# A change to a kernel

A Trainium2 kernel in Tile for eight cores. Each change is traced through the code before it is run; then its result is given, and at the end why.

## The reference

~~~python
import numpy as np
import jax
import jax.numpy as jnp
def _softmax(x, axis=-1):
    return jax.nn.softmax(x, axis=axis)
def _gelu(x):
    return jax.nn.gelu(x, approximate=True)
def _silu(x):
    return jax.nn.silu(x)
def _sigmoid(x):
    return jax.nn.sigmoid(x)
def _layernorm(x, axis=-1, eps=1e-05):
    m = jnp.mean(x, axis=axis, keepdims=True)
    v = jnp.var(x, axis=axis, keepdims=True)
    return (x - m) / jnp.sqrt(v + eps)
def _scatter_add(tgt, idx, src, axis=0):
    return tgt.at[idx].add(src)
def _segment_sum(src, seg, n):
    return jax.ops.segment_sum(src, seg, n)
kernel_name = 'mk_macaron_d1_jaxref_r4_0c7779'
def setup_float32(seed: int=0):
    np.random.seed(seed)
    _w = jnp.asarray
    def _L0_attn_setup():
        import math
        import jax, jax.numpy as jnp
        import numpy as np
        D_MODEL = 256
        N_HEADS = 16
        D_K = D_MODEL // N_HEADS
        D_C = 64
        B, S = (2, 512)
        key = jax.random.key(0)
        ks = jax.random.split(key, 7)
        sd = lambda fan_in: 1.0 / math.sqrt(fan_in)
        return {'x': jax.random.normal(ks[0], (B, S, D_MODEL), dtype=jnp.float32), 'W_dq': jax.random.uniform(ks[1], (D_MODEL, D_C), minval=-sd(D_MODEL), maxval=sd(D_MODEL), dtype=jnp.float32), 'W_uq': jax.random.uniform(ks[2], (D_C, N_HEADS * D_K), minval=-sd(D_C), maxval=sd(D_C), dtype=jnp.float32), 'W_dkv': jax.random.uniform(ks[3], (D_MODEL, D_C), minval=-sd(D_MODEL), maxval=sd(D_MODEL), dtype=jnp.float32), 'W_uk': jax.random.uniform(ks[4], (D_C, N_HEADS * D_K), minval=-sd(D_C), maxval=sd(D_C), dtype=jnp.float32), 'W_uv': jax.random.uniform(ks[5], (D_C, N_HEADS * D_K), minval=-sd(D_C), maxval=sd(D_C), dtype=jnp.float32), 'W_o': jax.random.uniform(ks[6], (N_HEADS * D_K, D_MODEL), minval=-sd(N_HEADS * D_K), maxval=sd(N_HEADS * D_K), dtype=jnp.float32)}
    _L0_attn_in = _L0_attn_setup()
    def _L0_ffn_setup():
        import jax, jax.numpy as jnp
        import numpy as np
        E = 8
        K = 2
        S = 1
        THRESHOLD = 0.7
        NORM_TOPK = True
        H = 256
        F = 256
        B, SEQ = (2, 256)
        key = jax.random.key(0)
        k1, k2, k3, k4, k5 = jax.random.split(key, 5)
        hidden_states = jax.random.normal(k1, (B, SEQ, H), jnp.float32)
        gate_weight = jax.random.normal(k2, (E, H), jnp.float32) * 0.02
        gate_up_proj = jax.random.normal(k3, (E, 2 * F, H), jnp.float32) * 0.02
        down_proj = jax.random.normal(k4, (E, H, F), jnp.float32) * 0.02
        sim = jax.random.uniform(k5, (E, E), jnp.float32)
        sim = (sim + sim.T) / 2.0
        sim = sim.at[jnp.arange(E), jnp.arange(E)].set(1.0)
        return {'hidden_states': hidden_states, 'gate_weight': gate_weight, 'gate_up_proj': gate_up_proj, 'down_proj': down_proj, 'similarity_matrix': sim}
    _L0_ffn_in = _L0_ffn_setup()
    _d = {'L0_attn_x': _L0_attn_in['x'], 'L0_attn_W_dq': _L0_attn_in['W_dq'], 'L0_attn_W_uq': _L0_attn_in['W_uq'], 'L0_attn_W_dkv': _L0_attn_in['W_dkv'], 'L0_attn_W_uk': _L0_attn_in['W_uk'], 'L0_attn_W_uv': _L0_attn_in['W_uv'], 'L0_attn_W_o': _L0_attn_in['W_o'], 'L0_ffn_gate_weight': _L0_ffn_in['gate_weight'], 'L0_ffn_gate_up_proj': _L0_ffn_in['gate_up_proj'], 'L0_ffn_down_proj': _L0_ffn_in['down_proj'], 'L0_ffn_similarity_matrix': _L0_ffn_in['similarity_matrix']}
    _x0 = _d['L0_attn_x']
    _d['L0_attn_x'] = jax.random.normal(jax.random.fold_in(jax.random.key(0), 1), (4, 1024, 256), dtype=_x0.dtype)
    del _x0
    return _d
def reference_float32(L0_attn_x, L0_attn_W_dq, L0_attn_W_uq, L0_attn_W_dkv, L0_attn_W_uk, L0_attn_W_uv, L0_attn_W_o, L0_ffn_gate_weight, L0_ffn_gate_up_proj, L0_ffn_down_proj, L0_ffn_similarity_matrix):
    def _L0_attn_ref(x, W_dq, W_uq, W_dkv, W_uk, W_uv, W_o):
        import math
        import jax, jax.numpy as jnp
        import numpy as np
        D_MODEL = 256
        N_HEADS = 16
        D_K = D_MODEL // N_HEADS
        D_C = 64
        B, S = (2, 512)
        Bx, Sx, _ = x.shape
        c_q = x @ W_dq
        Q = (c_q @ W_uq).reshape(Bx, Sx, N_HEADS, D_K)
        c_kv = x @ W_dkv
        K = (c_kv @ W_uk).reshape(Bx, Sx, N_HEADS, D_K)
        V = (c_kv @ W_uv).reshape(Bx, Sx, N_HEADS, D_K)
        scores = jnp.einsum('bqhd,bkhd->bhqk', Q, K) / math.sqrt(D_K)
        causal = jnp.tril(jnp.ones((Sx, Sx), dtype=bool))
        scores = jnp.where(causal, scores, -jnp.inf)
        attn = jax.nn.softmax(scores, axis=-1)
        out = jnp.einsum('bhqk,bkhd->bqhd', attn, V).reshape(Bx, Sx, N_HEADS * D_K)
        return out @ W_o
    def _L0_ffn_ref(hidden_states, gate_weight, gate_up_proj, down_proj, similarity_matrix):
        import jax, jax.numpy as jnp
        import numpy as np
        E = 8
        K = 2
        S = 1
        THRESHOLD = 0.7
        NORM_TOPK = True
        H = 256
        F = 256
        B, SEQ = (2, 256)
        b, s, h = hidden_states.shape
        x = hidden_states.reshape(-1, h)
        N = x.shape[0]
        logits = x @ gate_weight.T
        probs = jax.nn.softmax(logits.astype(jnp.float32), axis=-1)
        top_w, top_i = jax.lax.top_k(probs, K)
        if NORM_TOPK:
            top_w = top_w / jnp.clip(jnp.sum(top_w, -1, keepdims=True), 1e-12)
        primary_mask = jnp.zeros((E,), bool).at[top_i[:, :S].reshape(-1)].set(True)
        sim = jnp.where(primary_mask[None, :], similarity_matrix.astype(jnp.float32), -jnp.inf)
        best_j = jnp.argmax(sim, axis=-1)
        best_sim = jnp.max(sim, axis=-1)
        ids = jnp.arange(E)
        expert_map = jnp.where(~primary_mask & (best_sim >= THRESHOLD), best_j, ids)
        rerouted = expert_map[top_i]
        rows = jnp.arange(N)[:, None]
        dense = jnp.zeros((N, E), top_w.dtype).at[rows, rerouted].add(top_w)
        fw, fi = jax.lax.top_k(dense, K)
        combine = jnp.zeros((N, E), fw.dtype).at[rows, fi].add(jnp.where(fw > 0, fw, 0.0))
        gu = jnp.einsum('nh,efh->enf', x, gate_up_proj)
        g, u = jnp.split(gu, 2, axis=-1)
        hmid = jax.nn.silu(g) * u
        y = jnp.einsum('enf,ehf->enh', hmid, down_proj)
        out = jnp.einsum('ne,enh->nh', combine, y)
        return out.reshape(b, s, h)
    x = L0_attn_x
    x = x + 0.5 * _L0_ffn_ref(_layernorm(x, axis=-1), L0_ffn_gate_weight, L0_ffn_gate_up_proj, L0_ffn_down_proj, L0_ffn_similarity_matrix)
    x = x + _L0_attn_ref(_layernorm(x, axis=-1), L0_attn_W_dq, L0_attn_W_uq, L0_attn_W_dkv, L0_attn_W_uk, L0_attn_W_uv, L0_attn_W_o)
    x = x + 0.5 * _L0_ffn_ref(_layernorm(x, axis=-1), L0_ffn_gate_weight, L0_ffn_gate_up_proj, L0_ffn_down_proj, L0_ffn_similarity_matrix)
    return x
_drawn_inputs = setup_float32
def setup_float32(seed=0):
    import zlib
    import numpy as np
    out = dict(_drawn_inputs(seed))
    spreads = {}
    factors = {'L0_attn_W_dq': 8.0,
     'L0_attn_W_uq': 8.0,
     'L0_attn_W_dkv': 3.416,
     'L0_attn_W_uk': 8.0,
     'L0_attn_W_uv': 3.472,
     'L0_attn_W_o': 3.519,
     'L0_ffn_gate_weight': 5.39,
     'L0_ffn_gate_up_proj': 4.695,
     'L0_ffn_down_proj': 4.695}
    for name, (base, spread) in spreads.items():
        noise = np.random.default_rng([zlib.crc32(name.encode()), seed]).standard_normal(out[name].shape)
        drawn = base * np.exp(spread * noise) if base else spread * noise
        out[name] = jnp.asarray(drawn.astype(out[name].dtype))
    for name, factor in factors.items():
        out[name] = (out[name] * factor).astype(out[name].dtype)
    return out
def setup_inputs():
    return {k: jnp.asarray(v).astype(jnp.bfloat16) for k, v in setup_float32(0).items()}
def reference(**inputs):
    out = reference_float32(**{k: v.astype(jnp.float32) for k, v in inputs.items()})
    return jax.tree.map(lambda v: v.astype(jnp.bfloat16), out)
~~~

## The kernel

This version passes the check below.

~~~python
from collections import deque
import numpy as np
import concourse.bass as bass
from concourse import mybir
F16 = mybir.dt.float16
BF = mybir.dt.bfloat16
F32 = mybir.dt.float32
U32 = mybir.dt.uint32
ALU = mybir.AluOpType
ACT = mybir.ActivationFunctionType
AX = mybir.AxisListType
GROUPS = [list(range(8))]
BIG = 60000.0
def input_shard_spec():
    return {"L0_attn_x": (("core_a", "core_b"), None, None)}
class K:
    pass
def load_consts(k):
    nc, cp = k.nc, k.cp
    pid = nc.partition_id()
    k.par = pid % 2
    k.bat = pid // 2
    x = k.ins["L0_attn_x"]
    k.x = cp.tile([128, 4, 256], BF, name="x")
    xv = x[0].rearrange("(t a p q) d -> p a q t d", t=4, a=2, p=2, q=64)
    nc.sync.dma_start(out=k.x[0:64], in_=xv[bass.ds(k.par, 1), 0].squeeze(0))
    nc.scalar.dma_start(out=k.x[64:128], in_=xv[bass.ds(k.par, 1), 1].squeeze(0))
    cst = np.zeros((128, 681), np.float16)
    cst[:, 0:128] = np.eye(128)
    cst[:, 256:264] = np.arange(8)
    cst[16::32, 264] = 1.0
    for q in range(64):
        cst[q, 265 + q : 521 : 64] = 1.0
    for p in range(128):
        cst[p, 521 + 32 * (p // 32) + 16] = 1.0
        cst[p, 649 + p % 32] = 1.0
    cc = cp.tile([128, 681], F16, name="cst")
    nc.sync.dma_start(out=cc[:], in_=nc.inline_tensor(cst, name="c_cst")[:, :])
    k.id16 = cc[:, 0:128]
    k.sel = cc[:, 265:521]
    k.bm = cc[:, 521:649]
    k.seln = cc[:, 649:681]
    k.idb = cp.tile([128, 128], BF, name="idb")
    nc.vector.tensor_copy(k.idb[:], k.id16)
    k.mhalf = cp.tile([128, 4], F32, name="mhalf")
    nc.vector.memset(k.mhalf[:], -0.5)
    warm = cp.tile([128, 4], F32, name="warm")
    nc.scalar.activation(warm[:], k.mhalf[:], ACT.Silu)
    k.Vaug = cp.tile([128, 8, 16, 17], F16, name="Vaug")
    nc.vector.memset(k.Vaug[:, :, :, 16:17], 1.0)
    k.P = []
    for Tp in range(2):
        p = cp.tile([128, 2, 8, 4, 128], F16, name=f"P{Tp}")
        nc.vector.memset(p[:, :, 0, :, 0:64], 0.0)
        k.P.append(p)
    k.Qa = []
    for i in range(2):
        q = cp.tile([128, 4, 4, 4, 32], F16, name=f"Qa{i}")
        nc.gpsimd.memset(q[:], 0.0)
        k.Qa.append(q)
    k.Qb = []
    for i in range(2):
        q = cp.tile([128, 2, 4, 128], F16, name=f"Qb{i}")
        nc.vector.memset(q[:], 0.0)
        k.Qb.append(q)
    k.Wuk = cp.tile([64, 16, 32], BF, name="Wukp")
    k.Wuq = cp.tile([128, 16, 32], BF, name="Wuqp")
    nc.vector.memset(k.Wuk[:], 0.0)
    nc.vector.memset(k.Wuq[:], 0.0)
    k.zero = cp.tile([128, 512], F16, name="zero")
    nc.vector.memset(k.zero[:], 0.0)
    g, d = k.ins["L0_ffn_gate_up_proj"], k.ins["L0_ffn_down_proj"]
    gw = cp.tile([8, 256], BF, name="gw")
    nc.scalar.dma_start(out=gw[:], in_=k.ins["L0_ffn_gate_weight"][:, :])
    k.wg, k.wdn = [], []
    for e in range(0, 8, 2):
        wn = k.wp.tile([128, 2, 4, 256], BF, tag="wng", name="wng", bufs=4)
        nc.sync.dma_start(out=wn[:], in_=g[e : e + 2].rearrange("e (t p) h -> p e t h", p=128))
        k.wg += [wn[:, 0], wn[:, 1]]
    for e in range(0, 8, 4):
        wn = k.wp.tile([128, 4, 2, 256], BF, name="wnd", bufs=2)
        nc.sync.dma_start(out=wn[:], in_=d[e : e + 4].rearrange("e (t p) f -> p e t f", p=128))
        k.wdn += [wn[:, i] for i in range(4)]
    k.sim = cp.tile([8, 8], BF, name="sim")
    nc.sync.dma_start(out=k.sim[:], in_=k.ins["L0_ffn_similarity_matrix"][:, :])
    k.gw = gw
    k.wgT = cp.tile([128, 8, 2, 512], BF, name="wgT")
    k.wdT = cp.tile([128, 8, 2, 256], BF, name="wdT")
    k.cc = cc
    k.id32 = cp.tile([8, 8], F32, name="id32")
    nc.vector.tensor_copy(k.id32[:], k.id16[0:8, 0:8])
    k.iota8 = cp.tile([128, 8], F32, name="iota8")
    nc.vector.tensor_copy(k.iota8[:], cc[:, 256:264])
    k.kbias = cp.tile([128, 1], F32, name="kbias")
    nc.vector.tensor_copy(k.kbias[:], cc[:, 264:265])
    k.ones = cp.tile([128, 16], F16, name="ones")
    nc.vector.memset(k.ones[:], 1.0)
def gate_T(k):
    nc, cp = k.nc, k.cp
    mean = cp.tile([8, 1], F32, name="gmean")
    nc.vector.tensor_reduce(mean[:], k.gw[:], axis=AX.X, op=ALU.add)
    nc.vector.tensor_scalar(mean[:], mean[:], 1.0 / 256, None, ALU.mult)
    gc = cp.tile([8, 256], F32, name="gc")
    nc.vector.tensor_scalar(gc[:], k.gw[:], mean[:], None, ALU.subtract)
    gh = cp.tile([8, 2, 256], F16, name="gh")
    nc.vector.tensor_copy(gh[:, 0], gc[:])
    nc.vector.tensor_tensor(gh[:, 1], gc[:], gh[:, 0], ALU.subtract)
    k.gT = cp.tile([128, 2, 2, 8], F16, name="gT")
    gp = k.sm.tile([128, 2, 2, 8], F16, tag="sm", name="gp")
    for i in range(2):
        for hk in range(2):
            nc.tensor.transpose(gp[:, i, hk], gh[:, i, 128 * hk : 128 * hk + 128], k.id16[0:8, 0:8])
    nc.vector.tensor_copy(k.gT[:], gp[:])
def attn_consts(k):
    nc, cp = k.nc, k.cp
    m = np.zeros((2, 128, 1152), np.float16)
    q, kk = np.arange(64)[:, None], np.arange(128)[None, :]
    for p in range(2):
        one = np.where(kk > 64 * p + q, -BIG, 0.0).astype(np.float16)
        for h in range(2):
            m[p, :, 512 * h + 384 : 512 * h + 512] = np.tile(one[32 * h : 32 * h + 32], (4, 1))
        m[p, :, 1024:1152] = np.tile(one, (2, 1))
    mk = cp.tile([128, 1152], F16, name="mask")
    mt = nc.inline_tensor(m, name="c_mask")
    nc.sync.dma_start(out=mk[:], in_=mt[bass.ds(k.par, 1), :, :].squeeze(0))
    k.mrow = [mk[:, 512 * h : 512 * h + 512] for h in range(2)]
    k.maskq = mk[:, 1024:1152]
    k.Wd = cp.tile([128, 2, 128], BF, name="Wdc")
    nc.gpsimd.dma_start(out=k.Wd[:, :, 0:64], in_=k.ins["L0_attn_W_dkv"].rearrange("(t p) c -> p t c", p=128))
    nc.gpsimd.dma_start(out=k.Wd[:, :, 64:128], in_=k.ins["L0_attn_W_dq"].rearrange("(t p) c -> p t c", p=128))
    wuk = cp.tile([64, 256], BF, name="wuk")
    wuq = cp.tile([128, 256], BF, name="wuq")
    k.wuv = cp.tile([64, 256], BF, name="wuv")
    nc.sync.dma_start(out=wuk[:], in_=k.ins["L0_attn_W_uk"][:, :])
    nc.sync.dma_start(out=wuq[64:128, :], in_=k.ins["L0_attn_W_uq"][:, :])
    nc.sync.dma_start(out=k.wuv[:], in_=k.ins["L0_attn_W_uv"][:, :])
    k.wo = cp.tile([128, 2, 256], BF, name="wo")
    nc.sync.dma_start(out=k.wo[:], in_=k.ins["L0_attn_W_o"].rearrange("(t p) c -> p t c", p=128))
    nc.gpsimd.tensor_copy(k.Wuk[:, :, 0:16], wuk.rearrange("p (h d) -> p h d", d=16))
    nc.gpsimd.tensor_scalar(
        k.Wuq[64:128, :, 0:16], wuq[64:128, :].rearrange("p (h d) -> p h d", d=16), 0.25, 1.0, ALU.mult, ALU.mult
    )
def transpose_expert(k, e):
    nc = k.nc
    pg = k.mm.tile([128, 2, 512], BF, tag="mm", name="pg")
    for hk in range(2):
        for t in range(4):
            nc.tensor.transpose(pg[:, hk, 128 * t : 128 * t + 128], k.wg[e][:, t, 128 * hk : 128 * hk + 128], k.idb[:])
    if e % 3 == 2:
        nc.vector.tensor_copy(k.wgT[:, e], pg[:])
    else:
        nc.scalar.copy(k.wgT[:, e], pg[:])
def transpose_down(k, e):
    nc = k.nc
    pd = k.mm.tile([128, 2, 2, 256], BF, tag="mm", name="pd")
    for i in range(2):
        for fk in range(2):
            for t in range(2):
                nc.tensor.transpose(
                    pd[:, i, fk, 128 * t : 128 * t + 128], k.wdn[e + i][:, t, 128 * fk : 128 * fk + 128], k.idb[:]
                )
    nc.vector.tensor_copy(k.wdT[:, e : e + 2], pd[:])
class LN:
    def __init__(self, k, src, ts):
        nc, wp = k.nc, k.wp
        self.k = k
        mv = wp.tile([128, 2, 2], F32, name="mv", bufs=2)
        for i, t in enumerate(ts):
            st = wp.tile([128, 6], F32, name="st", bufs=2)
            nc.vector.bn_stats(st[:], src[:, t])
            nc.vector.bn_aggr(mv[:, i], st[:])
        rs = self.rs = wp.tile([128, 2], F32, name="rs", bufs=2)
        ve = wp.tile([128, 2], F32, name="ve", bufs=2)
        nc.vector.tensor_scalar(ve[:], mv[:, :, 1], 1e-5, None, ALU.add)
        nc.gpsimd.tensor_tensor(rs[:], ve[:], k.mhalf[:, 0:2], ALU.pow)
        self.xh = wp.tile([128, 2, 256], F16, name="xh", bufs=2)
        for i, t in enumerate(ts):
            nc.vector.tensor_scalar(
                self.xh[:, i], src[:, t], mv[:, i, 0:1], rs[:, i : i + 1], ALU.subtract, ALU.mult
            )
    def high(self):
        self.hi = transposed(self.k, self.xh, F16, "hT")
        return self
def transposed(k, xh, dt, name, bufs=2):
    nc = k.nc
    pt = k.sm.tile([128, 2, 256], dt, tag="sm", name="lnpt")
    xT = k.wp.tile([128, 2, 256], dt, name=name, bufs=bufs)
    for hk in range(2):
        for t in range(2):
            nc.tensor.transpose(
                pt[:, hk, 128 * t : 128 * t + 128],
                xh[:, t, 128 * hk : 128 * hk + 128],
                k.id16 if dt == F16 else k.idb[:],
            )
    nc.vector.tensor_copy(xT[:], pt[:])
    return xT
class Route:
    def __init__(self, k, src, ts, c, W, oh):
        self.k, self.src, self.ts, self.c, self.W, self.oh = k, src, ts, c, W, oh
    def split(self):
        k, nc, wp = self.k, self.k.nc, self.k.wp
        if self.src.dtype == BF:
            return
        t0, t1 = self.ts
        assert t1 > t0
        pair = self.src[:, t0 : t1 + 1 : t1 - t0]
        self.hl = wp.tile([128, 2, 2, 256], F16, name="hl", bufs=1)
        nc.gpsimd.tensor_copy(self.hl[:, 0], pair)
        nc.gpsimd.tensor_tensor(self.hl[:, 1], pair, self.hl[:, 0], ALU.subtract)
    def turn(self):
        k = self.k
        if self.src.dtype == BF:
            t0, t1 = self.ts
            self.xT = [transposed(k, self.src[:, t0 : t1 + 1 : t1 - t0], BF, "rT")]
        else:
            self.xT = [transposed(k, self.hl[:, i], F16, "rT") for i in range(2)]
    def choose(self):
        k, nc, wp, c, oh = self.k, self.k.nc, self.k.wp, self.c, self.oh
        lg = k.sm.tile([128, 2, 8], F32, tag="sm", name="lg")
        terms = [(x, i) for x in self.xT for i in range(2)]
        for t in range(2):
            n = 0
            for xT, i in terms:
                for hk in range(2):
                    nc.tensor.matmul(
                        lg[:, t],
                        lhsT=xT[:, hk, 128 * t : 128 * t + 128],
                        rhs=k.gT[:, i, hk],
                        start=n == 0,
                        stop=n == 2 * len(terms) - 1,
                    )
                    n += 1
        ls = wp.tile([128, 2, 8], F32, name="ls", bufs=2)
        nc.vector.tensor_copy(ls[:], lg[:])
        mx = self.mx = wp.tile([128, 2, 8], F32, name="mx8", bufs=2)
        ix = wp.tile([128, 2, 8], U32, name="ix8", bufs=2)
        for t in range(2):
            nc.vector.max(mx[:, t], ls[:, t])
        for t in range(2):
            nc.vector.max_index(ix[:, t], mx[:, t], ls[:, t])
        ixf = self.ixf = wp.tile([128, 2, 2], F32, name="ixf", bufs=2)
        nc.vector.tensor_copy(ixf[:], ix[:, :, 0:2])
        self.io = k.iota8.unsqueeze(1).to_broadcast([128, 2, 8])
        nc.vector.tensor_tensor(
            oh[:, 2 * c : 2 * c + 2], self.io, ixf[:, :, 0:1].to_broadcast([128, 2, 8]), ALU.is_equal
        )
    def weigh(self, rs, WT):
        k, nc, wp, c = self.k, self.k.nc, self.k.wp, self.c
        df = wp.tile([128, 2], F32, name="df", bufs=2)
        nc.gpsimd.tensor_tensor(df[:], self.mx[:, :, 1], self.mx[:, :, 0], ALU.subtract)
        nc.gpsimd.tensor_tensor(df[:], df[:], rs[:], ALU.mult)
        th = wp.tile([128, 2], F32, name="rth", bufs=2)
        nc.scalar.activation(th[:], df[:], ACT.Tanh, scale=0.5)
        oh2 = wp.tile([128, 2, 8], F32, name="oh2", bufs=2)
        nc.vector.tensor_tensor(oh2[:], self.io, self.ixf[:, :, 1:2].to_broadcast([128, 2, 8]), ALU.is_equal)
        w12 = wp.tile([128, 2, 2], F32, name="w12", bufs=2)
        nc.gpsimd.tensor_scalar(w12[:, :, 0], th[:], -1.0, 1.0, ALU.mult, ALU.add)
        nc.gpsimd.tensor_scalar(w12[:, :, 1], th[:], 1.0, None, ALU.add)
        dn = wp.tile([128, 2], F32, name="dn", bufs=2)
        nc.gpsimd.tensor_tensor(dn[:], w12[:, :, 0], w12[:, :, 1], ALU.add)
        nc.gpsimd.tensor_scalar(dn[:], dn[:], 1e-12, None, ALU.max)
        nc.vector.reciprocal(dn[:], dn[:])
        nc.gpsimd.tensor_tensor(w12[:], w12[:], dn.unsqueeze(2).to_broadcast([128, 2, 2]), ALU.mult)
        nc.gpsimd.tensor_tensor(oh2[:], oh2[:], w12[:, :, 1:2].to_broadcast([128, 2, 8]), ALU.mult)
        wa = wp.tile([128, 2, 8], F32, name="wa", bufs=2)
        nc.gpsimd.tensor_tensor(
            wa[:], self.oh[:, 2 * c : 2 * c + 2], w12[:, :, 0:1].to_broadcast([128, 2, 8]), ALU.mult
        )
        nc.gpsimd.tensor_tensor(self.W[:, 2 * c : 2 * c + 2], wa[:], oh2[:], ALU.add)
        pw = k.sm.tile([8, 2, 128], F16, tag="sm", name="pw")
        for t in range(2):
            nc.tensor.transpose(pw[:, t], self.W[:, 2 * c + t], k.id16)
        nc.vector.tensor_copy(WT[:, 256 * c : 256 * c + 256], pw.rearrange("p t q -> p (t q)"))
def primary_exchange(k, oh, name):
    nc, wp = k.nc, k.wp
    pc = k.sm.tile([16, 4, 8], F32, tag="sm", name="pc")
    nc.tensor.matmul(pc[:], lhsT=k.ones[:], rhs=oh[:], start=True, stop=True)
    cnt = wp.tile([16, 8], F32, name=name + "cnt")
    nc.vector.tensor_reduce(cnt[:], pc.rearrange("p t e -> p e t"), axis=AX.X, op=ALU.add)
    allc = wp.tile([16, 8, 8], F32, name=name + "allc")
    with k.tc.collective(replica_groups=GROUPS, shared_outs=[allc[:]], sems=1) as cc:
        inc = cc.remote_dma_broadcast_einops(allc[:], cnt[:], remote_sem=cc.sems[0], repeat="R p f -> S p R f")
        cc.wait_inc(cc.sems[0], inc, acquire=[allc[:]])
    tot = wp.tile([8, 8], F32, name=name + "tot")
    nc.vector.tensor_reduce(tot[:], allc[0:8].rearrange("p r e -> p e r"), axis=AX.X, op=ALU.add)
    prim = wp.tile([8, 8], F32, name=name + "prim")
    nc.gpsimd.tensor_scalar(prim[:], tot[:], 0.5, None, ALU.is_gt)
    pen = wp.tile([8, 8], F32, name=name + "pen")
    nc.gpsimd.tensor_scalar(pen[:], prim[:], -1.0, 1e30, ALU.add, ALU.mult)
    sm = wp.tile([8, 8], F32, name=name + "sm")
    nc.gpsimd.tensor_tensor(sm[:], k.sim[:], prim[:], ALU.mult)
    nc.gpsimd.tensor_tensor(sm[:], sm[:], pen[:], ALU.add)
    bm = wp.tile([8, 8], F32, name=name + "bm")
    bi = wp.tile([8, 8], U32, name=name + "bi")
    nc.vector.max(bm[:], sm[:])
    nc.vector.max_index(bi[:], bm[:], sm[:])
    bj = wp.tile([8, 1], F32, name=name + "bj")
    nc.gpsimd.tensor_copy(bj[:], bi[:, 0:1])
    pself = wp.tile([8, 8], F32, name=name + "pself")
    nc.gpsimd.tensor_tensor(pself[:], prim[:], k.id32[:], ALU.mult)
    own = wp.tile([8, 1], F32, name=name + "own")
    nc.vector.tensor_reduce(own[:], pself[:], axis=AX.X, op=ALU.add)
    cond = wp.tile([8, 1], F32, name=name + "cond")
    nc.gpsimd.tensor_scalar(cond[:], bm[:, 0:1], 0.7, None, ALU.is_ge)
    nown = wp.tile([8, 1], F32, name=name + "nown")
    nc.gpsimd.tensor_scalar(nown[:], own[:], -1.0, -1.0, ALU.add, ALU.mult)
    nc.gpsimd.tensor_tensor(cond[:], cond[:], nown[:], ALU.mult)
    mj = wp.tile([8, 8], F32, name=name + "mj")
    nc.vector.scalar_tensor_tensor(mj[:], k.iota8[0:8, :], bj[:, 0:1], k.id32[:], ALU.is_equal, ALU.subtract)
    nc.vector.scalar_tensor_tensor(mj[:], mj[:], cond[:, 0:1], k.id32[:], ALU.mult, ALU.add)
    mb = wp.tile([8, 8], F16, name=name + "mb")
    nc.vector.tensor_scalar(mb[:], mj[:], 0.25, None, ALU.mult)
    return mb
def moe_gu(k, xT, hu, e, silu):
    nc, wp = k.nc, k.wp
    p = [k.mm.tile([128, 512], F32, tag="mm", name=n) for n in ("g", "u")]
    for s, off in ((0, 0), (1, 256)):
        for fh in range(2):
            for hk in range(2):
                nc.tensor.matmul(
                    p[s][:, 256 * fh : 256 * fh + 256],
                    lhsT=k.wgT[:, e, hk, off + 128 * fh : off + 128 * fh + 128],
                    rhs=xT[:, hk, :],
                    start=hk == 0,
                    stop=hk == 1,
                )
    ho = hu[:, e].rearrange("p a b -> p (a b)")
    if silu:
        sg = wp.tile([128, 512], F32, name="th", bufs=3)
        nc.scalar.activation(sg[:], p[0][:], ACT.Silu)
        nc.vector.scalar_tensor_tensor(ho, sg[:], 2.0, p[1][:], ALU.mult, ALU.mult)
        return
    th = wp.tile([128, 512], F32, name="th", bufs=3)
    nc.scalar.activation(th[:], p[0][:], ACT.Tanh, scale=0.5)
    hg = wp.tile([128, 512], F32, name="hg", bufs=2)
    nc.vector.scalar_tensor_tensor(hg[:], th[:], 1.0, p[0][:], ALU.add, ALU.mult)
    nc.vector.tensor_tensor(ho, hg[:], p[1][:], ALU.mult)
def moe_wb(k, mb, WT, c):
    nc, wp = k.nc, k.wp
    wb = wp.tile([128, 8, 256], F16, name="wb", bufs=2)
    for q in range(4):
        pb = k.mm.tile([128, 2, 256], F32, tag="mm", name="pb")
        for i in range(2):
            nc.tensor.matmul(
                pb[:, i], lhsT=mb[:, 2 * q + i : 2 * q + i + 1].to_broadcast([8, 128]), rhs=WT[:, 256 * c : 256 * c + 256], start=True, stop=True
            )
        nc.scalar.copy(wb[:, 2 * q : 2 * q + 2], pb[:])
    return wb
def moe_hw(k, hu, wb, on_pool):
    nc, wp = k.nc, k.wp
    hw = [None] * 8
    for e in sorted(range(8), key=lambda e: e not in on_pool):
        hw[e] = wp.tile([128, 2, 256], F16, name=f"hw{e}", bufs=1)
        eng = nc.gpsimd if e in on_pool else nc.vector
        eng.tensor_tensor(hw[e][:], hu[:, e], wb[:, e].unsqueeze(1).to_broadcast([128, 2, 256]), ALU.mult)
    return hw
def moe_down(k, hw, i, out, res):
    nc = k.nc
    acc = k.sm.tile([128, 256], F32, tag="sm", name="acc")
    for e in range(8):
        for fk in range(2):
            nc.tensor.matmul(
                acc[:],
                lhsT=hw[e][:, fk, 128 * i : 128 * i + 128],
                rhs=k.wdT[:, e, fk, :],
                start=e == 0 and fk == 0,
                stop=e == 7 and fk == 1,
            )
    nc.vector.tensor_tensor(out, acc[:], res, ALU.add)
def project_c(k, ln, c, cT):
    nc = k.nc
    pc = k.sm.tile([128, 256], F32, tag="sm", name="pcT")
    for hk in range(2):
        nc.tensor.matmul(pc[:], lhsT=k.Wd[:, hk], rhs=ln.hi[:, hk, :], start=hk == 0, stop=hk == 1)
    nc.vector.tensor_copy(cT[:, c], pc[:])
def exchange_c(k, cT, c, crecv):
    with k.tc.collective(replica_groups=GROUPS, shared_outs=[crecv[:]], sems=1) as cc:
        inc = cc.remote_dma_broadcast_einops(
            crecv[:], cT[0:64, c], remote_sem=cc.sems[0], repeat="R p f -> S p R f"
        )
        cc.wait_inc(cc.sems[0], inc, acquire=[crecv[:]])
def build_kv(k, crecv, c):
    nc, wp = k.nc, k.wp
    kvx = wp.tile([64, 4, 2, 64], F16, name="kvx", bufs=2)
    rv = crecv.rearrange("p (b r) f -> p b r f", r=2)[:, bass.ds(k.bat, 1)].squeeze(1)
    nc.gpsimd.tensor_copy(
        kvx.rearrange("p j r t -> p r j t"), rv.rearrange("p r (j t) -> p r j t", t=64)
    )
    kf = kvx.rearrange("p j r t -> p (j r t)")
    for T in range(4):
        pk = k.mm.tile([128, 512], F32, tag="mm", name="pk")
        nc.tensor.matmul(
            pk[:], lhsT=k.Wuk[:, 4 * T : 4 * T + 4].rearrange("p h d -> p (h d)"), rhs=kf[:], start=True, stop=True
        )
        nc.scalar.activation(k.KT[:, T, 512 * c : 512 * c + 512], pk[:], ACT.Identity, bias=k.kbias[:])
    for q in range(2):
        pv = k.mm.tile([128, 2, 256], F32, tag="mm", name="pv")
        for i in range(2):
            o = 256 * q + 128 * i
            nc.tensor.matmul(pv[:, i], lhsT=kf[:, o : o + 128], rhs=k.wuv[:], start=True, stop=True)
        i = 4 * c + 2 * q
        nc.vector.tensor_copy(k.Vaug[:, i : i + 2, :, 0:16], pv.rearrange("p i (h d) -> p i h d", d=16))
def project_q(k, cT, J, Ts, stop):
    nc = k.nc
    c, o, n = J // 2, 128 * (J % 2), len(Ts)
    pq = k.pqp.tile([128, n, 128], F32, tag="pq", name="pq")
    for x, T in enumerate(Ts):
        nc.tensor.matmul(
            pq[:, x],
            lhsT=k.Wuq[64:128, 4 * T : 4 * T + 4].rearrange("p h d -> p (h d)"),
            rhs=cT[64:128, c, o : o + 128],
            start=x == 0,
            stop=stop and x == n - 1,
            skip_group_check=True,
        )
    return pq
def queries(k, cT, J, i):
    nc = k.nc
    pq = project_q(k, cT, J, range(4), True)
    Q = k.wp.tile([128, 4, 128], F16, name="Q1", bufs=1)
    nc.scalar.copy(Q[:], pq[:])
    for g in range(4):
        r = slice(32 * g, 32 * g + 32)
        nc.gpsimd.tensor_copy(k.Qa[i][r, :, :, g], Q[r].rearrange("p t (a n) -> p t a n", n=32))
    return k.Qa[i]
def queries_max(k, cT, J, Tp, mx):
    nc = k.nc
    R = k.wp.tile([128, 8, 32], F16, name="R", bufs=1)
    nc.vector.tensor_tensor(
        R[:],
        k.seln.unsqueeze(1).to_broadcast([128, 8, 32]),
        mx.rearrange("p x a -> p (x a)").unsqueeze(2).to_broadcast([128, 8, 32]),
        ALU.mult,
    )
    pq = project_q(k, cT, J, (2 * Tp, 2 * Tp + 1), False)
    nc.tensor.matmul(
        pq.rearrange("p x q -> p (x q)"),
        lhsT=k.bm,
        rhs=R.rearrange("p b n -> p (b n)"),
        start=False,
        stop=True,
        skip_group_check=True,
    )
    Q = k.Qb[Tp]
    for g in range(4):
        r = slice(32 * g, 32 * g + 32)
        if g % 2:
            nc.vector.tensor_copy(Q[r, :, g], pq[r])
        else:
            nc.scalar.copy(Q[r, :, g], pq[r])
    return Q
def row_max(k, Q, J, Tp, mx):
    nc, wp = k.nc, k.wp
    for x in range(2):
        T = 2 * Tp + x
        for a in range(4):
            n = (2 * J + a // 2 + 1) * 128
            mt = wp.tile([128, 1], F32, name="mt", bufs=4)
            for s in range(0, n, 512):
                w = min(512, n - s)
                whole = s + w == n
                ps = k.mm.tile([128, 512], F32, tag="mm", name="p1")
                nc.tensor.matmul(
                    ps[:, 0:w],
                    lhsT=Q[:, T, a].rearrange("p g n -> p (g n)"),
                    rhs=k.KT[:, T, s : s + w],
                    start=True,
                    stop=True,
                )
                junk = wp.tile([128, 512], F16, name="junk", bufs=2)
                nc.vector.tensor_tensor_reduce(
                    out=junk[:, 0:w],
                    in0=ps[:, 0:w],
                    in1=k.mrow[a % 2][:, 512 - w : 512] if whole else k.zero[:, 0:w],
                    scale=-1.0,
                    scalar=mt[:] if s else 3.0e38,
                    op0=ALU.add,
                    op1=ALU.min,
                    accum_out=mx[:, x, a : a + 1] if whole else mt[:],
                )
                yield
def scores_exp(k, Q2, J, Tp):
    nc = k.nc
    for x in range(2):
        for b in range(2 * J + 2):
            i = 2 * J + 1 - b
            lo = 64 if b == 0 else 0
            ps = k.mm.tile([128, 4, 128], F32, tag="mm", name="p2")
            nc.tensor.matmul(
                ps[:, :, lo:128],
                lhsT=k.KT[:, 2 * Tp + x, 128 * i : 128 * i + 128],
                rhs=Q2[:, x, :, lo:128],
                start=True,
                stop=b > 1,
                skip_group_check=True,
            )
            if b < 2:
                nc.tensor.matmul(
                    ps[:, :, lo : lo + 64],
                    lhsT=k.maskq,
                    rhs=k.sel.rearrange("p (g n) -> p g n", g=4),
                    start=False,
                    stop=True,
                    skip_group_check=True,
                )
            nc.scalar.activation(k.P[Tp][:, x, b, :, lo:128], ps[:, :, lo:128], ACT.Exp)
            yield
def attn_out(k, J):
    nc, wp = k.nc, k.wp
    av = k.sm.tile([128, 16, 17], F32, tag="sm", name="av")
    for T in range(4):
        for g in range(4):
            h = 4 * T + g
            for b in range(2 * J + 2):
                i = 2 * J + 1 - b
                nc.tensor.matmul(
                    av[:, h],
                    lhsT=k.P[T // 2][:, T % 2, b, g],
                    rhs=k.Vaug[:, i, h],
                    start=(h == 0 and b == 0),
                    stop=b == 2 * J + 1,
                    skip_group_check=True,
                )
        if T % 2:
            yield
    rc = wp.tile([128, 16, 1], F32, name="rc", bufs=2)
    nc.vector.reciprocal(rc[:], av[:, :, 16:17])
    at = wp.tile([128, 16, 16], F16, name="at", bufs=2)
    nc.vector.tensor_tensor(at[:], av[:, :, 0:16], rc.to_broadcast([128, 16, 16]), ALU.mult)
    af = at.rearrange("p h d -> p (h d)")
    yield
    pt = k.sm.tile([128, 2, 128], F16, tag="sm", name="atp")
    for kt in range(2):
        nc.tensor.transpose(pt[:, kt], af[:, 128 * kt : 128 * kt + 128], k.id16)
    aT = wp.tile([128, 2, 128], F16, name="aT", bufs=2)
    nc.vector.tensor_copy(aT[:], pt[:])
    yield
    po = k.sm.tile([128, 256], F32, tag="sm", name="po")
    for kt in range(2):
        nc.tensor.matmul(po[:], lhsT=aT[:, kt], rhs=k.wo[:, kt], start=kt == 0, stop=kt == 1)
    nc.vector.tensor_tensor(k.x2[:, J], po[:], k.x1[:, J], ALU.add)
    yield
def attention(k, cT, extra):
    stages = [(J, Tp) for J in (0, 1, 3, 2) for Tp in range(2)]
    aux = deque()
    Q1 = {}
    def step():
        while aux:
            try:
                next(aux[0])
                return
            except StopIteration:
                aux.popleft()
    mx = {}
    def maxima(J, Tp):
        mx[(J, Tp)] = k.wp.tile([128, 2, 4], F16, name="mx", bufs=2)
        yield from row_max(k, Q1[J], J, Tp, mx[(J, Tp)])
    def exps(J, Tp):
        Q2 = queries_max(k, cT, J, Tp, mx[(J, Tp)])
        yield from scores_exp(k, Q2, J, Tp)
    order = [st[0] for st in stages if st[1] == 0]
    Q1[order[0]] = queries(k, cT, order[0], 0)
    for t in range(len(stages) + 2):
        units = []
        if t < len(stages):
            J, Tp = stages[t]
            n = 16 if J >= 2 else 8
            g = maxima(J, Tp)
            units += [((i + 0.5) / n, g) for i in range(n)]
        if 0 < t <= len(stages):
            J, Tp = stages[t - 1]
            n = 4 * J + 4
            g = exps(J, Tp)
            units += [(0.3 + 0.7 * (i + 0.5) / n, g) for i in range(n)]
        if t > 1 and stages[t - 2][1] == 1:
            aux.append(attn_out(k, stages[t - 2][0]))
        aux.extend(extra.get(t, ()))
        units.sort(key=lambda u: u[0])
        for i, (_, g) in enumerate(units):
            next(g)
            step()
            if i == len(units) // 4 and t + 1 < len(stages) and stages[t + 1][0] not in Q1:
                J = stages[t + 1][0]
                Q1[J] = queries(k, cT, J, order.index(J) % 2)
    while aux:
        step()
def store(k, ot, t):
    nc, tc = k.nc, k.tc
    ev = k.wp.tile([128, 8, 256], BF, tag="wng", name="ev", bufs=4)
    with tc.collective(replica_groups=GROUPS, shared_outs=[ev[:]], sems=1) as cc:
        inc = cc.remote_dma_broadcast_einops(ev[:], ot[:], remote_sem=cc.sems[0], repeat="R p f -> S p R f")
        cc.wait_inc(cc.sems[0], inc, acquire=[ev[:]])
    for a in range(2):
        eng = nc.sync if a == 0 else nc.scalar
        for b in range(4):
            eng.dma_start(
                out=k.outs[0][b].rearrange("(t a p q) d -> t a q p d", t=4, a=2, p=2, q=64)[t, a],
                in_=ev[64 * a : 64 * a + 64, 2 * b : 2 * b + 2],
            )
def kernel(tc, ins, outs):
    nc = tc.nc
    k = K()
    k.tc, k.nc, k.ins, k.outs = tc, nc, ins, outs
    PS = bass.MemoryType.PSUM
    with (
        tc.tile_pool(name="cp", bufs=1) as cp,
        tc.tile_pool(name="wp", bufs=1) as wp,
        tc.tile_pool(name="mmp", bufs=5, space=PS) as mm,
        tc.tile_pool(name="pqp", bufs=1, space=PS) as pqp,
        tc.tile_pool(name="smp", bufs=2, space=PS) as sm,
    ):
        k.cp, k.wp, k.mm, k.sm, k.pqp = cp, wp, mm, sm, pqp
        load_consts(k)
        k.x1 = cp.tile([128, 4, 256], F32, name="x1")
        k.x2 = cp.tile([128, 4, 256], F32, name="x2")
        k.KT = cp.tile([128, 4, 1024], F16, name="KT")
        cT = cp.tile([128, 2, 256], F16, name="cT")
        hu = [cp.tile([128, 8, 2, 256], F16, name=f"hu{c}") for c in range(2)]
        def router(n):
            oh = wp.tile([128, 4, 8], F16, name="onehot" + n)
            W = wp.tile([128, 4, 8], F16, name="W" + n)
            WT = wp.tile([8, 512], F16, name="WT" + n)
            return oh, W, WT
        oh, W, WT = router("1")
        gate_T(k)
        rt = [Route(k, k.x, (2 * c, 2 * c + 1), c, W, oh) for c in range(2)]
        for r in rt:
            r.turn()
        ln = [LN(k, k.x, (0, 1)).high()]
        for r in rt:
            r.choose()
        mb = primary_exchange(k, oh, "m")
        ln.append(LN(k, k.x, (2, 3)).high())
        for c in range(2):
            rt[c].weigh(ln[c].rs, WT)
        for e in range(8):
            transpose_expert(k, e)
        for e in range(8):
            moe_gu(k, ln[0].hi, hu[0], e, True)
        attn_consts(k)
        for e in range(0, 8, 2):
            transpose_down(k, e)
        def mid(c):
            wb = moe_wb(k, mb, WT, c)
            hw = moe_hw(k, hu[c], wb, (6, 7))
            for i in range(2):
                moe_down(k, hw, i, k.x1[:, 2 * c + i], k.x[:, 2 * c + i])
            la = LN(k, k.x1, (2 * c, 2 * c + 1)).high()
            project_c(k, la, c, cT)
            crecv = cp.tile([64, 8, 256], F16, name=f"crecv{c}")
            exchange_c(k, cT, c, crecv)
            return crecv
        def mid_steps(c):
            wb = moe_wb(k, mb, WT, c)
            yield
            hw = moe_hw(k, hu[c], wb, (6, 7))
            yield
            yield
            for i in range(2):
                moe_down(k, hw, i, k.x1[:, 2 * c + i], k.x[:, 2 * c + i])
                yield
            la = LN(k, k.x1, (2 * c, 2 * c + 1))
            yield
            yield
            la.high()
            yield
            project_c(k, la, c, cT)
            crecv = cp.tile([64, 8, 256], F16, name=f"crecv{c}")
            exchange_c(k, cT, c, crecv)
            cr.append(crecv)
            yield
        cr = []
        for _ in mid_steps(0):
            pass
        for e in range(5):
            moe_gu(k, ln[1].hi, hu[1], e, True)
        build_kv(k, cr[0], 0)
        def gu_b():
            for e in range(5, 8):
                moe_gu(k, ln[1].hi, hu[1], e, False)
                yield
        oh2, W2, WT2 = router("2")
        halves = [(0, 1), (2, 3)]
        ln2 = [None, None]
        def head2(c):
            r = Route(k, k.x2, halves[c], c, W2, oh2)
            l = ln2[c] = LN(k, k.x2, halves[c])
            r.split()
            yield
            yield
            l.high()
            yield
            yield
            r.turn()
            yield
            yield
            r.choose()
            yield
            yield
            yield
            yield
            r.weigh(l.rs, WT2)
            yield
        def kv_b():
            build_kv(k, cr[1], 1)
            yield
        def gu_a(lo, hi, silu):
            for e in range(lo, hi):
                moe_gu(k, ln2[0].hi, hu[0], e, silu)
                yield
                yield
        if True:
            attention(k, cT, {0: [gu_b(), mid_steps(1)], 4: [kv_b()], 5: [head2(0), gu_a(0, 8, False)]})
        for _ in head2(1):
            pass
        mb = primary_exchange(k, oh2, "m")
        for e in range(8):
            moe_gu(k, ln2[1].hi, hu[1], e, True)
        for c in range(2):
            wb = moe_wb(k, mb, WT2, c)
            hw = moe_hw(k, hu[c], wb, (7,))
            for i, t in enumerate(halves[c]):
                ot = wp.tile([128, 256], BF, name="ot", bufs=2)
                moe_down(k, hw, i, ot[:], k.x2[:, t])
                store(k, ot, t)
~~~

## The check

Each version is built for the chip and then run in the instruction-level simulator with its race detector on. The run must end, and the outputs must be finite and agree with the reference within bounds. A version can fail by a data race, a semaphore race, a deadlock, NaN or inf, wrong values, a read of memory that it has not written, or a refusal by the build. The simulator fills memory that was never written with NaN and refuses most reads of bytes that still belong to an earlier tile. Tile gives a tile its slot at its first write; tiles of one tag take their slots in the order in which the code first writes them, while other ready work may be reordered; a deadlock over slots is found when the kernel is built. The race detector takes semaphore waits and drains, with what follows from them, as order. Queue order serves between TensorE's matmuls and transposes, except in the row-tile case below; on another engine it does not order a compute instruction's write after an earlier compute instruction's read, whatever the distance. It also counts as data races, when nothing orders them, two engines on one PSUM bank and 32-partition quadrant, reads included; two matmuls from different row tiles of one tiling mode into one bank and quadrant; and two Pool instructions in which different Q7 cores both read or both write the same 16 partitions, the cores being counted from each operand's start partition. A wait on an engine's compute instruction covers its earlier compute instructions. Most reads of SBUF or PSUM bytes last written under another tensor's name are refused, padding included.

## Change 1, to the kernel above

~~~diff
--- before.py
+++ after.py
@@ -571,7 +571,7 @@
             J, Tp = stages[t - 1]
             n = 4 * J + 4
             g = exps(J, Tp)
-            units += [(0.3 + 0.7 * (i + 0.5) / n, g) for i in range(n)]
+            units += [((i + 0.3) / n if i else -1.0, g) for i in range(n)]
         if t > 1 and stages[t - 2][1] == 1:
             aux.append(attn_out(k, stages[t - 2][0]))
         aux.extend(extra.get(t, ()))
~~~

### Trace

1. The diff has one hunk, in `attention`. It alters only the sort keys of the `exps` units. The first unit of each stage gets -1.0 and the others get (i+0.3)/n, where they had 0.3+0.7(i+0.5)/n. No shape or tag changes. What moves is the code order of `queries_max` (R, tag pq, Qb) and `scores_exp` (tag mm, writes of `k.P[Tp]`) against maxima units, `queries` and aux steps.

2. Are the unit counts still met? `row_max` yields 8 times for J=0 and J=1 (n at most 512), and 16 for J=2 and J=3 (n from 640 to 1024, two chunks each). `scores_exp` yields 2(2J+2)=4J+4. Neither generator is exhausted, so `next(g)` raises nothing.

3. Does the early `queries_max` read an unfinished mx? Stage t-1's maxima all ran in iteration t-1, the last `accum_out` coming before its final yield. mx has bufs=2, and the tile two stages back was read in iteration t-1. This closes.

4. Can pq (one slot) block itself? `queries_max` writes pq and evacuates it with four copies before the first score; `queries` does write and copy in one call. Each is complete within one unit, never nested, so no slot cycle arises.

5. Does KT's second half arrive in time? At t=4, unit 0 is exps(1,1), reading only blocks 0 to 3; its `step()` runs `kv_b`. The maxima of J=3 come after that. This closes.

6. Who reads P when exps now writes first? `attn_out(k, J)` is appended at t with `stages[t - 2][1] == 1`. At t=3 that is `attn_out(0)`, while exps works on stages[2]=(1,0), which writes `k.P[0]`. Both P tiles are allocated once, without rotation. The reader uses `lhsT=k.P[T // 2][:, T % 2, b, g]`; its first step takes T=0 and T=1, all from P[0].

7. With the old keys at t=3, maxima come at .0625, .1875, .3125, and the first exps at .34375. Aux was free: t=0 and t=1 gave 8+12 steps for three gu_b steps and about ten of `mid_steps(1)`. So `attn_out(0)` read P[0] before exps(1,0) wrote it.

8. With the new keys the first unit at t=3 is exps(1,0) with x=0, b=0. `next(g)` precedes `step()`, so `nc.scalar.activation(k.P[Tp][:, x, b, :, lo:128], ...)` overwrites P[0][:,0,0,:,64:128] with J=1 data. Only then does `attn_out(0)` trace its matmuls for T=0. Tile orders accesses as traced, so this is an ordered read of the wrong contents, not a race. Heads 0 to 3, queries 64 to 127 of tile 0, take key block 1's weights from query tile 1 against key block 3.

9. The same happens at t=5 (`attn_out(1)` against (3,0)) and t=7 (`attn_out(3)` against (2,0)). At t=9 no exps remain. P[1] is safe: it is read on the second step at t=3 and written at t=4.

10. Are results merely wrong, or not finite? Scale of the scores: c_q has std about 8·0.577=4.6, and Q about 8·4.6·0.577=21. c_kv is about 3.416·0.577=1.97, K about 8·1.97·0.577=9. A score is about sqrt(16)·21·9/4, near 190. Thus softmax is almost one-hot, and P in F16 becomes 0 once a score lies about 17 below the maximum.

11. Correction to step 10: 8·0.577 is the c_q figure since sqrt(256)/16=1; the values stand.

12. For J=0, rows 64 to 127, the maximum falls in block 1 for about 20 to 40% of rows. Block 0 then mostly holds zeros. The substituted values come from J=1 rows, whose maximum lies in block 3 in about 8 to 20% of cases; otherwise they are zeros too. So many rows have every weight zero, and column 16 of `av`, the sum against the ones in Vaug, is exactly 0. `nc.vector.reciprocal(rc[:], av[:, :, 16:17])` gives inf, and `av[:, :, 0:16]` times rc is 0·inf, NaN. With 64 rows and four heads per core on eight cores, this is practically sure. It passes through `po` into x2.

13. Weighing: build, slots and semaphores show nothing new. The fault is certain in code order, on every schedule: P[0] is overwritten before its reader. Wrong finite values occur in other rows, but zero denominators make NaN first in `at` of tile 0. Forecast: NaN or inf, with plain wrong values as the lesser possibility.

Verdict before the run: it produces NaN or inf (chance of passing: 3 in 100).

### Result

The version produced NaN or inf.

~~~text
concourse.bass_interp.WorkerFailure: Worker process crashed during simulation: 1 (exit code 1), 2 (exit code 1), 4 (exit code 1), 5 (exit code 1), 6 (exit code 1), 7 (exit code 1), 8 (exit code 1)
Worker 1 raised bass_rust.NonfiniteError: rc_1204 has 592 nonfinite elements, 1.806640625%
(The other workers' errors are in this exception's `raised`, and on stderr.)
~~~

## Trying a fix

Step 8 found it. Likely `rc_1204` is `rc` read through `to_broadcast([128, 16, 16])`: 592 of its 32768 elements is 1.806640625%, so 37 reciprocals repeated 16 times. The first `attn_out` step, which reads `P[0]`, must be traced before the early exps unit.

~~~diff
--- before.py
+++ after.py
@@ -574,5 +574,7 @@
             units += [((i + 0.3) / n if i else -1.0, g) for i in range(n)]
         if t > 1 and stages[t - 2][1] == 1:
-            aux.append(attn_out(k, stages[t - 2][0]))
+            out = attn_out(k, stages[t - 2][0])
+            next(out)
+            aux.append(out)
         aux.extend(extra.get(t, ()))
         units.sort(key=lambda u: u[0])
~~~

The first `next` traces every read of `P[0]` before unit 0, at t=3, 5 and 7; the second step still reads `P[1]` before t+1 writes it. Earlier aux work has ended by then, so the order in `sm` stays av, atp, po, and no unit takes an `sm` slot. The new keys stay. The small risk left is a fault that the stop hid; none is seen in pq, mx, Qa or Qb. Chance of passing: 93 in 100.

The patched version passed the check.

The pass confirms that the patched version gives right values in the simulator; it was not run on a chip. It does not show which tile failed. The patch cures the fault and keeps all new keys. It gives up that the exps unit is traced first at t=3, 5 and 7: 16 to 64 matmuls of `attn_out` now precede it. A second buffer for `P[0]` would be another place, but it takes 16 KiB per partition, which the kernel's other SBUF tiles do not leave free.

## Why change 1 failed

The rule is code order: Tile keeps a write behind the reads traced before it, but a reader traced after the write gets the new contents. `k.P` holds one tile per `Tp`, allocated once, so nothing keeps the older weights. Before the change only the sort keys protected them: maxima units came first, and their `step()` calls traced the `P[0]` reads ahead of the first exps unit.

On a chip the same instruction order would give wrong weights and zero denominators: real harm, not run.

The trace in hindsight. Step 8 decided it, and step 12 carried it to the zero denominator. Step 13 puts the first NaN in `at`; the message names rc, whose infinities step 12 had derived. The run ended there, before any NaN in `at` was reported. The counts of steps 2 and 7 hold on recounting: 8 or 16 maxima units, 4J+4 score units, .34375 for the old first exps. The 20 to 40% shares in step 12 were estimates of the data; the message shows that non-finite reciprocals occur, not those rates. It settles the doubt of step 10, not which tile failed first.

To carry over. When a change moves a producer's first unit to the front of an interleaved loop, check for each buffer allocated once, without rotation, that the last reader of the old bytes which that unit overwrites is still traced before the write.
